# A change to a kernel

A Trainium2 kernel in raw Bass. Each change is traced through the code before it is run; then its result is given, and at the end why.

## The inputs

From the reference program:

~~~python
kernel_name = 'mk_sandwich_d1_jaxref_r4_190b6e'
_drawn_inputs = setup_inputs
def setup_inputs(seed: int=0):
    np.random.seed(seed)
    _w = jnp.asarray
    def _L0_attn_setup():
        import jax, jax.numpy as jnp
        import numpy as np
        H = 16
        def rotate_half(x):
            x1 = x[..., ::2]
            x2 = x[..., 1::2]
            return jnp.concatenate((-x2, x1), axis=-1)
        def rope_cache(n, hd):
            freqs = 10000.0 ** (-jnp.arange(0, hd, 2, dtype=jnp.float32) / hd)
            angles = jnp.arange(n, dtype=jnp.float32)[:, None] * freqs
            sin = jnp.sin(angles)
            cos = jnp.cos(angles)
            sin = jnp.stack([sin, sin], axis=-1).reshape(n, hd)
            cos = jnp.stack([cos, cos], axis=-1).reshape(n, hd)
            return (sin, cos)
        key = jax.random.key(seed)
        k1, k2, k3 = jax.random.split(key, 3)
        dim, inner = (256, 256)
        x = jax.random.normal(k1, (2, 512, dim), dtype=jnp.float32)
        w_qkv = jax.random.normal(k2, (dim, 3 * inner), dtype=jnp.float32) * dim ** (-0.5)
        w_out = jax.random.normal(k3, (inner, dim), dtype=jnp.float32) * inner ** (-0.5)
        b_out = jnp.zeros((dim,), dtype=jnp.float32)
        return {'x': x, 'w_qkv': w_qkv, 'w_out': w_out, 'b_out': b_out}
    _L0_attn_in = _L0_attn_setup()
    def _L0_ffn_setup():
        import jax, jax.numpy as jnp
        import numpy as np
        TOP_K = 2
        key = jax.random.key(seed)
        ks = jax.random.split(key, 7)
        B, L, D, H, E, S = (2, 512, 256, 128, 16, 512)
        s = lambda fan_in: (1.0 / np.sqrt(fan_in)).astype(np.float32)
        return {'x': jax.random.normal(ks[0], (B, L, D), jnp.float32), 'gate_w': jax.random.normal(ks[1], (E, D), jnp.float32) * s(D), 'w1': jax.random.normal(ks[2], (E, H, D), jnp.float32) * s(D), 'w2': jax.random.normal(ks[3], (E, D, H), jnp.float32) * s(H), 'sfc1': jax.random.normal(ks[4], (S, D), jnp.float32) * s(D), 'sfc2': jax.random.normal(ks[5], (S, D), jnp.float32) * s(D), 'sfc3': jax.random.normal(ks[6], (D, S), jnp.float32) * s(S)}
    _L0_ffn_in = _L0_ffn_setup()
    _d = {'L0_attn_x': _L0_attn_in['x'], 'L0_attn_w_qkv': _L0_attn_in['w_qkv'], 'L0_attn_w_out': _L0_attn_in['w_out'], 'L0_attn_b_out': _L0_attn_in['b_out'], 'L0_ffn_gate_w': _L0_ffn_in['gate_w'], 'L0_ffn_w1': _L0_ffn_in['w1'], 'L0_ffn_w2': _L0_ffn_in['w2'], 'L0_ffn_sfc1': _L0_ffn_in['sfc1'], 'L0_ffn_sfc2': _L0_ffn_in['sfc2'], 'L0_ffn_sfc3': _L0_ffn_in['sfc3']}
    _x0 = _d['L0_attn_x']
    _d['L0_attn_x'] = jax.random.normal(jax.random.fold_in(jax.random.key(seed), 1), (8, 512, 256), dtype=_x0.dtype)
    del _x0
    return _d
def setup_inputs(seed=0):
    import zlib
    import numpy as np
    out = dict(_drawn_inputs(seed))
    spreads = {'L0_attn_b_out': (0.0, 0.1)}
    factors = {}
    for name, (base, spread) in spreads.items():
        noise = np.random.default_rng([zlib.crc32(name.encode()), seed]).standard_normal(out[name].shape)
        drawn = base * np.exp(spread * noise) if base else spread * noise
        out[name] = jnp.asarray(drawn.astype(out[name].dtype))
    for name, factor in factors.items():
        out[name] = (out[name] * factor).astype(out[name].dtype)
    return out
~~~

## The kernel

This version passes the check below. Parts that the changes do not touch are left out, as marked.

~~~python
import concourse.bass as bass
from concourse import mybir
from contextlib import ExitStack
B, N, D, H, HD = 8, 512, 256, 16, 16
P = 128
QT = N // P
DC = D // P
GH = 4
NG = H // GH
EPS = 1e-5
F32 = mybir.dt.float32
F32R = mybir.dt.float32r
ALU = mybir.AluOpType
ACT = mybir.ActivationFunctionType
AX = mybir.AxisListType
def later(count):
    return not isinstance(count, int) or count > 0
def attention(nc, ctx, x_in, w_qkv, cos_in, sin_in, ident_in, rows_in, X, O, ident, ident_r):
    def sb(name, shape, dt=F32):
        return ctx.enter_context(nc.sbuf_tensor(name, shape, dt))
    def ps(name, shape):
        return ctx.enter_context(nc.psum_tensor(name, shape, F32))
    def sem(name):
        return ctx.enter_context(nc.semaphore(name))
    w_hi = sb("w_hi", [P, DC, 3 * D], F32R)
    w_lo = sb("w_lo", [P, DC, 3 * D], F32R)
# ... lines 27 to 32 stand in the diff
    vareps = sb("vareps", [P, QT])
    rstd = sb("rstd", [P, QT])
    xt_hi = sb("xt_hi", [P, DC, N], F32R)
    xt_lo = sb("xt_lo", [P, DC, N], F32R)
    qk_raw = [sb(f"qk_raw{i}", [P, 2 * D]) for i in range(2)]
    scratch = sb("scratch", [P, QT * D])
    xn = scratch[:, :].rearrange("p (t d) -> p t d", d=D)
    rope_a, rope_b = scratch[:, 0:2 * D], scratch[:, 2 * D:4 * D]
    qk = [sb(f"qk{i}", [P, QT, 2 * D]) for i in range(2)]
    v_aug = [sb(f"v_aug{i}", [P, QT, H, 2 * HD]) for i in range(2)]
    turned_hi = [sb(f"turned_hi{k}", [P, N], F32R) for k in "qk"]
    turned_lo = [sb(f"turned_lo{k}", [P, N], F32R) for k in "qk"]
    q_st = [sb(f"q_st{i}", [P, 4, N], F32R) for i in range(3)]
    k_st = [sb(f"k_st{i}", [P, 4, N], F32R) for i in range(3)]
    probs_all = sb("probs", [P, 4, 2, N])
# ... lines 48 to 56 stand in the diff
    score = ps("score", [P, 2, N])
    ring = [ps(f"ring{i}", [P, 2, N]) for i in range(2)]
    av = ps("av", [P, N])
    misc = ps("misc", [P, N])
# ... lines 61 to 68 stand in the diff
        sem(x) for x in "qk_ps qk_out v_ps v_done rope_part rope_part_v rope_sum qk_done".split())
    turn_ps, high_done, low_done, nat_ps, max_done, nm_hi, nm_done = (
        sem(x) for x in "turn_ps high_done low_done nat_ps max_done nm_hi nm_done".split())
    mt_ps, mt_done, sc_ps, exp_done, av_ps, ot_done, nt_ps, rden_done, on_done = (
        sem(x) for x in "mt_ps mt_done sc_ps exp_done av_ps ot_done nt_ps rden_done on_done".split())
    stored, placed = ([sem(f"{x}{k}") for k in "qk"] for x in ("stored", "placed"))
    max_placed = [sem(f"max_placed{i}") for i in range(2)]
    x_v = x_in.rearrange("b (t p) d -> p (b t) d", p=P)
    w_v = w_qkv.rearrange("(c p) n -> p c n", p=P)
# ... lines 78 to 85 stand in the diff
    def av_at(G, r):
        if r % 2:
# ... lines 88 to 120 stand in the diff
        heads = lambda x: x.rearrange("p (h d) -> p h d", d=HD)
        src = heads(qk_raw[t % 2][:, :])
        c = cos[:, t, :].unsqueeze(1).broadcast_to([P, 2 * H, HD])
        engine.tensor_tensor(heads(a), src, c, ALU.mult).then_inc(done, 1)
        for half in range(2):
            cols = slice(8 * half, 8 * half + 8)
            engine.tensor_tensor(heads(b)[:, :, cols], src[:, :, 1 - half::2],
                                 sin[:, t, cols].unsqueeze(1).broadcast_to([P, 2 * H, 8]), ALU.mult).then_inc(done, 1)
    def wait_placed(engine, J, kind):
        engine.wait_ge(placed[kind], 16 * 6 * (J + 1))
# ... lines 131 to 138 stand in the diff
        sp.dma_start(ident[:, :], ident_in).then_inc(tables, 16)
        sp.dma_start(cos[:, :, :], cos_in.rearrange("(t p) d -> p t d", p=P)).then_inc(tables, 16)
        sp.dma_start(sin[:, :, :], sin_in.rearrange("(t p) d -> p t d", p=P)).then_inc(tables, 16)
        for b in range(1, B):
            sp.dma_start(X[:, b * QT:(b + 1) * QT, :], x_v[:, b * QT:(b + 1) * QT, :]).then_inc(x_rest, 16)
        fill = rows_in.rearrange("(n s p) d -> n p s d", n=FILLS, p=P)
        def store(J, kind):
            for part, (src, done) in enumerate(((turned_hi, high_done), (turned_lo, low_done))):
                sp.wait_ge(done, J * 2 + kind + 1)
                sp.dma_start(turned[J % 2, kind, part], src[kind][:, :].bitcast(F32)).then_inc(stored[kind], 16)
        def place(J, kind):
            sp.wait_ge(stored[kind], 32 * (J + 1))
            if J >= 3:
                sp.wait_ge(sc_ps, (J - 3) * 32 + 32)
            st = (q_st, k_st)[kind][J % 3]
            for off, part in ((0, 0), (16, 1 - kind), (32, kind)):
                heads = turned[J % 2, kind, part].rearrange("(h a d) n -> a d h n", a=2, d=HD)
                for a in range(2):
                    sp.dma_start(st[64 * a + off:64 * a + off + HD, :, :].bitcast(F32), heads[a]).then_inc(placed[kind], 16)
        def place_maxima(G):
            sp.wait_ge(mt_done, G + 1)
            for p in range(2):
                for a in range(2):
                    i = 2 * p + a
# ... lines 163 to 178 stand in the diff
        sp.wait_ge(filled, 16 * FILLS)
# ... lines 180 to 197 stand in the diff
                pool.wait_ge(xn_done, b * QT)
            nc.gpsimd.tensor_tensor(rstd[:, :], vareps[:, :], halves[:, :], ALU.pow).then_inc(rstd_done, 1)
        def rope(b, t, elsewhere=2):
            n = b * QT + t
            pool.wait_ge(qk_out, n + 1)
            if n > 0:
                pool.wait_ge(qk_done, n)
            if b > 1 and t == 0:
                pool.wait_ge(turn_ps, (b - 1) * QT)
            if t == 0 and b > 0:
                pool.wait_ge(xt_ps, (b + 1) * DC)
# ... lines 209 to 226 stand in the diff
                act.wait_ge(xt_ps, b * DC + n + 1)
                if b > 0 and n == 0:
                    act.wait_ge(v_ps, b * 2)
                nc.scalar.copy(xt_hi[:, n, :], bank[:, :]).then_inc(xth_done, 1)
            if what == "qk":
                act.wait_ge(qk_ps, b * QT + n + 1)
                if b * QT + n > 1:
                    act.wait_ge(qk_done, b * QT + n - 1)
                nc.scalar.copy(qk_raw[n % 2][:, :], bank[:, :]).then_inc(qk_out, 1)
            if what == "v":
                act.wait_ge(v_ps, b * 2 + n + 1)
                if b > 1 and n == 0:
                    act.wait_ge(av_ps, (b - 1) * NG * QT)
                nc.scalar.copy(v_aug[b % 2][:, 2 * n:2 * n + 2, :, 0:HD].rearrange("p t h d -> p (t h) d"),
                               bank[:, :].rearrange("p (h d) -> p h d", d=HD)).then_inc(v_done, 1)
        def misc_job(what, Gm, p):
            if what == "turn":
                act.wait_ge(turn_ps, Gm * 2 + p + 1)
                if Gm > 0:
                    act.wait_ge(stored[p], 32 * Gm)
                nc.scalar.copy(turned_hi[p][:, :], misc[:, :]).then_inc(high_done, 1)
            elif what == "m":
                act.wait_ge(mt_ps, Gm + 1)
# ... lines 250 to 256 stand in the diff
            if G > 0:
                act.wait_ge(nt_ps, G)
            nc.scalar.copy(o_t[:, :], av[:, :]).then_inc(ot_done, 1)
        act.wait_ge(tables, 48)
# ... lines 261 to 267 stand in the diff
            if G >= 0:
                R = G * 8 + r
                before = G * QT + r // 2 - 1
                if before > 0:
                    act.wait_ge(av_ps, before)
                for a in range(2):
                    act.wait_ge(sc_ps, R * 2 + a + 1)
                    nc.scalar.activation(probs[r // 2 % 2][r % 2][:, a, :], score[:, a, :], ACT.Exp,
                                         scale=HD ** -0.5).then_inc(exp_done, 1)
            if r == 1 and G > 0:
                out_job(G - 1)
            if misc_at(G, r):
                misc_job(*misc_at(G, r))
        out_job(NGT - 1)
    def vector_engine(dve):
        def norm_stats(b, t):
            dve.sem_inc(held, 1)
            nc.vector.bn_stats(stats[:, t, :], X[:, b * QT + t, :]).then_inc(stats_done, 1)
        def norm_aggregate(b):
            dve.wait_ge(stats_done, b * QT + QT)
            dve.sem_inc(held, 1)
            for t in range(QT):
                nc.vector.bn_aggr(meanvar[:, t, :], stats[:, t, :]).then_inc(aggr_done, 1)
            dve.wait_ge(aggr_done, b * QT + QT)
            nc.vector.tensor_scalar_add(vareps[:, :], meanvar[:, :, 1], EPS).then_inc(var_done, 1)
# ... lines 293 to 300 stand in the diff
                                    ALU.subtract, ALU.mult).then_inc(xn_done, 1)
        def xt_low(b, c, bank=misc):
            dve.wait_ge(xth_done, b * DC + c + 1)
            nc.vector.tensor_tensor(xt_lo[:, c, :], bank[:, :], xt_hi[:, c, :].bitcast(F32),
                                    ALU.subtract).then_inc(xtl_done, 1)
        def turned_low(J, kind):
            dve.wait_ge(high_done, J * 2 + kind + 1)
            nc.vector.tensor_tensor(turned_lo[kind][:, :], misc[:, :], turned_hi[kind][:, :].bitcast(F32),
                                    ALU.subtract).then_inc(low_done, 1)
# ... lines 310 to 337 stand in the diff
                O[:, b * QT:(b + 1) * QT, g * GH * HD:(g + 1) * GH * HD].rearrange("p t (i j) -> p t i j", i=GH),
                view[:, :, 0:HD].rearrange("p (t i) j -> p t i j", t=QT),
                rden[:, :].rearrange("p (t i) -> p t i", t=QT).unsqueeze(3).broadcast_to([P, QT, GH, HD]),
                ALU.mult).then_inc(on_done, 1)
        dve.wait_ge(x_first, 16)
        for t in range(QT):
            norm_stats(0, t)
        norm_aggregate(0)
        dve.wait_ge(w_hi_done, 2)
        nc.vector.tensor_tensor(w_lo[:, :, :], w_raw[:, :, :], w_hi[:, :, :].bitcast(F32),
                                ALU.subtract).then_inc(w_split, 1)
        for t in range(QT):
# ... lines 350 to 355 stand in the diff
            pa, pb = (probs[1][0][:, i, :] for i in range(2))
            rope_products(nc.vector, t, pa, pb, rope_part_v)
            dve.wait_ge(rope_part_v, (t // 2 + 1) * 3)
            nc.vector.tensor_tensor(qk[0][:, t, :], pa, pb, ALU.add).then_inc(rope_sum, 1)
# ... lines 360 to 383 stand in the diff
                norm_aggregate(norm_at(G))
            if norm_at(G) is not None and r == 6:
                for t in range(QT):
                    norm_apply(norm_at(G), t)
    def tensor_engine(pe):
        def a_job(b, what, n, bank=misc):
            if what == "xt":
                if n == 0:
                    pe.wait_ge(xn_done, b * QT + QT)
                for t in range(QT):
                    last = nc.tensor.transpose(bank[:, t * P:(t + 1) * P], xn[:, t, n * P:(n + 1) * P], ident[:, :])
                last.then_inc(xt_ps, 1)
                return
            if what == "qk":
# ... lines 398 to 402 left out
            terms = [(k, t, c, x, w) for k, t in enumerate(tiles) for c in range(DC)
                     for x, w in ((xt_lo, w_hi), (xt_hi, w_lo), (xt_hi, w_hi))]
            for j, (k, t, c, x, w) in enumerate(terms):
                last = nc.tensor.matmul(bank[:, k * width:(k + 1) * width], x[:, c, t * P:(t + 1) * P], w[:, c, cols],
                                        start=j == 0, stop=j == len(terms) - 1, skip_group_check=True)
            last.then_inc(qk_ps if what == "qk" else v_ps, 1)
        def misc_free(job):
            if job not in MISC_BEFORE:
                pe.wait_ge(qk_out, QT)
                return
            what, Gm, n = MISC_BEFORE[job]
            if what == "turn":
# ... lines 415 to 420 stand in the diff
                pe.wait_ge(qk_out, Gm * QT + n + 1)
            else:
                pe.wait_ge(v_done, Gm * 2 + n + 1)
        def misc_job(job):
            what, Gm, p = job
            misc_free(job)
            if what == "turn":
                b, half = Gm // 2, Gm % 2
                pe.wait_ge(qk_done, b * QT + QT)
                for t in range(QT):
                    last = nc.tensor.transpose(misc[:, t * P:(t + 1) * P], qk[b % 2][:, t, (2 * p + half) * P:(2 * p + half + 1) * P],
# ... lines 432 to 459 stand in the diff
                                        start=True, stop=True)
            last.then_inc(nat_ps, 1)
        def scores(G, p, kt, a):
            R = G * 8 + kt * 2 + p
            if kt == 0 and a == 0:
                pe.wait_ge(max_placed[G % 2], 64 * (G // 2 + 1))
# ... lines 466 to 468 left out
            rows = slice(64 * a, 64 * a + 64)
            nc.tensor.matmul(score[:, a, :], k[rows, kt * P:(kt + 1) * P], q[rows, :], start=True, stop=True).then_inc(sc_ps, 1)
        def attend(G, kt):
            b, g = G // NG, G % NG
            pe.wait_ge(exp_done, G * 16 + kt * 4 + 4)
            if kt == 0:
                pe.wait_ge(v_done, b * 2 + 2)
                if G > 0:
                    pe.wait_ge(ot_done, G)
            for i in range(GH):
# ... lines 479 to 493 stand in the diff
            if job == DC:
                pe.wait_ge(w_split, 1)
                pe.wait_ge(xtl_done, DC)
            elif job > DC:
                what_before, n_before = A_JOBS[job - 2]
# ... lines 499 to 518 stand in the diff
S = 512
SC = S // P
U32 = mybir.dt.uint32
TILES = 2 * NT + E
class Chain:
    def __init__(self, engine, semaphore, per):
        self.engine, self.semaphore, self.per, self.round, self.n = engine, semaphore, per, 0, 0
# ... lines 526 to 531 left out
def for_rows(engine, row):
    row(0)
    with engine.Fori(1, B) as b:
# ... lines 535 to 549 left out
def feed_forward(nc, ctx, w_out, b_out, gate_t, experts_t, iota_in, upper_in, steps_in, rows128_in, rows_in, rows_out, out, X, O, ident):
    def sb(name, shape, dt=F32):
        return ctx.enter_context(nc.sbuf_tensor(name, shape, dt))
    def sem(name):
        return ctx.enter_context(nc.semaphore(name))
# ... lines 555 to 558 left out
    CHUNK = ALL // B
    weights = sb("weights", [P, ALL // P, 2, P], F32R)
    iota = sb("iota", [P, E])
    rows128 = sb("rows128", [P, NT])
    halves = sb("halves32", [P, QT])
    ids = sb("ids", [P, NT, 2])
    wts = sb("wts", [P, NT, 2])
    owner_i = sb("owner_i", [1, TILES], mybir.dt.int32)
    slots_i = sb("slots_i", [P, NT, 2], U32)
    def three(out_ap, pieces, first=True, last=True):
        k = 0
        for st, mv in pieces:
            for a, b in ((st[1], mv[0]), (st[0], mv[1]), (st[0], mv[0])):
# ... lines 572 to 574 left out
    def three_acc(out_ap, st, mv, start, stop):
        for k, (a, b) in enumerate(((st[1], mv[0]), (st[0], mv[1]), (st[0], mv[0]))):
# ... lines 577 to 586 left out
    def in_row(b):
        return not isinstance(b, int) or 0 <= b < B
    def row_steps(engine, step):
        for s in range(4):
            step(s)
        with engine.Fori(4, B - 1) as s:
            step(s)
        for s in range(B - 1, B + 3):
            step(s)
    with ExitStack() as sub:
# ... lines 597 to 599 left out
        small_in, small_hi, small_lo = (psem(x) for x in "small_in small_hi small_lo".split())
        raw_in, raw_hi, raw_lo = ([psem(f"{x}{h}") for h in range(2)] for x in ("raw_in", "raw_hi", "raw_lo"))
        flat_s, ta_s, ha_s, la_s, proj_s, bn1_s, ag1_s, var1_s, pow1_s, nmr1_s = (
            psem(x) for x in "flat ta ha la proj bn1 ag1 var1 pow1 nmr1".split())
        z_s, x1_s, bn2_s, ag2_s, var2_s, pow2_s, nmr2_s = (psem(x) for x in "z x1 bn2 ag2 var2 pow2 nmr2".split())
        x2_s, tc_s, keep_s, hc_s, lc_s, gate_s, lt_s, lg_s, chain_s, gap_s, ratio_s, route_s = (
            psem(x) for x in "x2 tc keep hc lc gate lt lg chain gap ratio route".split())
# ... lines 607 to 611 left out
        raw = [sbt(f"raw{h}", [P, n * P]) for h, (b0, n) in enumerate(PORTIONS)]
# ... lines 613 to 615 left out
        ta_hi, ta_lo, tc_hi, tc_lo = (sbt(x, [P, DC, N], F32R) for x in ("ta_hi", "ta_lo", "tc_hi", "tc_lo"))
# ... lines 617 to 635 left out
        def sync(sp):
            sp.dma_start(small_raw[:, 0:GW], w_out).then_inc(small_in, 16)
            sp.dma_start(small_raw[:, GW:BIAS], gate_t).then_inc(small_in, 16)
            sp.dma_start(small_raw[:, BIAS:], b_out[None, :].broadcast_to([P, D])).then_inc(small_in, 16)
            sp.dma_start(iota[:, :], iota_in).then_inc(small_in, 16)
            sp.dma_start(rows128[:, :], rows128_in).then_inc(small_in, 16)
            def step(s):
                if in_row(s):
                    for h, (b0, n) in enumerate(PORTIONS):
                        if later(s):
                            sp.wait_ge(raw_lo[h], s)
                        sp.dma_start(raw[h][:, :], experts_t[:, bass.ds(s * CHUNK + b0 * P, n * P)]).then_inc(raw_in[h], 16)
            row_steps(sp, step)
        def gpsimd(pool):
            nc.gpsimd.memset(halves[:, :], -0.5).then_inc(halves_s, 1)
            pool.wait_ge(halves_s, 1)
            def step(s):
# ... lines 653 to 666 left out
                if in_row(s):
                    for h in range(2):
                        pool.wait_ge(raw_hi[h], s + 1)
                        nc.gpsimd.tensor_tensor(portion(s, h, 1), raw[h][:, :].rearrange("p (a r) -> p a r", r=P),
                                                portion(s, h, 0).bitcast(F32), ALU.subtract).then_inc(raw_lo[h], 1)
            row_steps(pool, step)
        def scalar(act):
            def split(s, h):
                act.wait_ge(raw_in[h], (s + 1) * 16)
                nc.scalar.copy(portion(s, h, 0), raw[h][:, :].rearrange("p (a r) -> p a r", r=P)).then_inc(raw_hi[h], 1)
# ... lines 677 to 727 left out
        def vector(dve):
# ... lines 729 to 744 left out
            def step(s):
                if in_row(s):
                    for c in range(DC):
                        dve.wait_ge(ha_s, s * DC + c + 1)
                        nc.vector.tensor_tensor(ta_lo[:, c, :], bank_a[c][:, :], ta_hi[:, c, :].bitcast(F32), ALU.subtract).then_inc(la_s, 1)
                e = s - 3
                if in_row(e):
# ... lines 752 to 758 left out
                    nc.vector.tensor_tensor(gap[:, :], top[:, :, 1], top[:, :, 0], ALU.subtract).then_inc(gap_s, 1)
# ... lines 760 to 764 left out
                if in_row(b):
                    dve.wait_ge(z_s, b * QT + QT)
                    nc.vector.tensor_tensor(tiles_of(X, b), tiles_of(X, b), tiles_of(O, b), ALU.add).then_inc(x1_s, 1)
                b = s - 2
                if in_row(b):
                    for c in range(DC):
                        dve.wait_ge(hc_s, b * DC + c + 1)
                        nc.vector.tensor_tensor(tc_lo[:, c, :], bank_c[c][:, :], tc_hi[:, c, :].bitcast(F32), ALU.subtract).then_inc(lc_s, 1)
# ... lines 773 to 797 left out
            nc.vector.tensor_tensor(small_l[:, :], small_raw[:, :], small_h[:, :].bitcast(F32), ALU.subtract).then_inc(small_lo, 1)
            row_steps(dve, step)
        def tensor(pe):
            def transposes(banks, src, sem):
                for c in range(DC):
                    for t in range(QT):
                        last = nc.tensor.transpose(banks[c][:, t * P:(t + 1) * P], src[:, t, c * P:(c + 1) * P], ident[:, :])
                    last.then_inc(sem, 1)
# ... lines 806 to 857 left out
    def shared_expert(stack, name, b0, moved_s, counted_s):
        (flat_s, tr_s, hi_s, lo_s, a_s, g_s, silu_s, h_s, hh_s, hl_s, y_s, out_s) = (
            stack.enter_context(nc.semaphore(f"{name}_{x}")) for x in "flat tr hi lo a g silu h hh hl y out".split())
# ... lines 861 to 867 left out
        class Steps:
# ... lines 869 to 895 left out
            def low(dve, r):
                for c in range(DC):
                    dve.wait_ge(hi_s, r * DC + c + 1)
                    nc.vector.tensor_tensor(t_lo[:, c, :], bank_t[c][:, :], t_hi[:, c, :].bitcast(F32), ALU.subtract).then_inc(lo_s, 1)
# ... lines 900 to 904 left out
            def hidden_low(dve, r, n):
                dve.wait_ge(hh_s, r * SC + n + 1)
                nc.vector.tensor_tensor(h_lo[n % 2][:, :], silu[n % 2][:, :], h_hi[n % 2][:, :].bitcast(F32), ALU.subtract).then_inc(hl_s, 1)
# ... lines 908 to 948 left out
    with ExitStack() as sub:
        psem = lambda name: sub.enter_context(nc.semaphore(name))
        sbt = lambda name, shape, dt=F32: sub.enter_context(nc.sbuf_tensor(name, shape, dt))
        in_s, hot_s, const_s, pe_s, chain_s, place_s, moved_s, row_s = (psem("s_" + x) for x in "in hot const pe chain place moved row".split())
# ... lines 953 to 963 left out
        place = sbt("place", [P, NT, E])
# ... lines 965 to 971 left out
        def sync(sp):
            sp.dma_start(upper[:, :], upper_in).then_inc(in_s, 16)
            sp.dma_start(steps[:, :], steps_in[0:1, :]).then_inc(in_s, 16)
            sp.wait_ge(in_s, 32)
# ... lines 976 to 998 left out
        def vector(dve):
# ... lines 1000 to 1022 left out
            nc.vector.tensor_tensor(passed[:, :, :], steps[:, :].unsqueeze(2).broadcast_to([1, TILES, E]), end[es][0:1, :].unsqueeze(1).broadcast_to([1, TILES, E]), ALU.is_ge).then_inc(hot_s, 1)
# ... lines 1024 to 1054 left out
    with ExitStack() as sub:
        psem = lambda name: sub.enter_context(nc.semaphore(name))
        sbt = lambda name, shape, dt=F32: sub.enter_context(nc.sbuf_tensor(name, shape, dt))
        (xt_s, xhi_s, xlo_s, h_s, pre_s, silu_s, gt_s, ghi_s, glo_s, y_s, yb_s) = (
            psem("m_" + x) for x in "xt xhi xlo h pre silu gt ghi glo y yb".split())
        load_s = [psem(f"m_load{i}") for i in range(4)]
        store_s = [psem(f"m_store{i}") for i in range(2)]
        rows = [sbt(f"m_rows{i}", [P, 2, D]) for i in range(4)]
# ... lines 1063 to 1083 left out
        def sync(sp):
            def load(two, j, round_):
                if later(round_):
                    sp.wait_ge(xt_s, (two - 3) * 2)
                sp.dma_start(rows[j][:, :, :], in_v[bass.ds(two, 1)].rearrange("a p f d -> p (a f) d")).then_inc(load_s[j], 16)
# ... lines 1089 to 1093 left out
        def gpsimd(pool):
            def store(four, half):
                pool.wait_ge(yb_s, four * 4 + 4)
                pool.dma_start(out_v[bass.ds(four, 1)].rearrange("a p f d -> p (a f) d"), y[half][:, :, :]).then_inc(store_s[half], 16)
# ... lines 1098 to 1100 left out
            for half in range(2):
                pool.wait_ge(store_s[half], 16 * (TILES // 8))
        def scalar(act):
            def step(s, i, eight):
# ... lines 1105 to 1114 left out
                if valid(s - 4):
                    j = (i - 4) % 8
                    before = eight if j < 4 else eight - 1
                    act.wait_ge(y_s, s - 3)
                    if j % 4 == 0 and later(before):
                        act.wait_ge(store_s[j // 4], before * 16)
# ... lines 1121 to 1127 left out
        def vector(dve):
            def step(s, i, eight):
                if valid(s):
                    dve.wait_ge(xhi_s, s + 1)
                    nc.vector.tensor_tensor(x_lo[i % 2][:, :], bank_x[i % 2][:, :], x_hi[i % 2][:, :].bitcast(F32), ALU.subtract).then_inc(xlo_s, 1)
# ... lines 1133 to 1183 left out
    with ExitStack() as sub:
# ... lines 1185 to 1219 left out
        def scalar(act):
            def normalise(b):
                act.wait_ge(nmr_s, b + 1)
                for t in range(QT):
                    nc.scalar.activation(one(O, b * QT + t), one(O, b * QT + t), ACT.Identity,
                                         bias=nmr[:, t:t + 1], scale=rstd[:, t:t + 1]).then_inc(z_s, 1)
# ... lines 1226 to 1324 left out
def transformer_layer(nc, x, w_qkv, w_out, b_out, gate_t, experts_t, cos, sin, ident_in, iota,
                      upper, steps, rows128, rows_in, rows_out, out):
    with ExitStack() as ctx:
        X = ctx.enter_context(nc.sbuf_tensor("X", [P, NT, D], F32))
        O = ctx.enter_context(nc.sbuf_tensor("O", [P, NT, D], F32))
        ident = ctx.enter_context(nc.sbuf_tensor("identity", [P, P], F32))
# ... lines 1331 to 1338 left out
def kernel(L0_attn_x, L0_attn_w_qkv, L0_attn_w_out, L0_attn_b_out, L0_ffn_gate_w, L0_ffn_w1, L0_ffn_w2,
# ... lines 1340 to 1343 left out
    def rows(a):
# ... lines 1345 to 1380 left out
~~~

## The check

Each version is built for the chip and then run in the instruction-level simulator with its race detector on. The run must end, and the outputs must be finite and agree with the reference within bounds. A version can fail by a data race, a semaphore race, a deadlock, NaN or inf, wrong values, a read of memory that it has not written, or a refusal by the build. The simulator fills memory that was never written with NaN and refuses most reads of bytes that still belong to an earlier tile. The race detector takes semaphore waits and drains, with what follows from them, as order. Queue order serves between TensorE's matmuls and transposes, except in the row-tile case below; on another engine it does not order a compute instruction's write after an earlier compute instruction's read, whatever the distance. It also counts as data races, when nothing orders them, two engines on one PSUM bank and 32-partition quadrant, reads included; two matmuls from different row tiles of one tiling mode into one bank and quadrant; and two Pool instructions in which different Q7 cores both read or both write the same 16 partitions, the cores being counted from each operand's start partition. A wait on an engine's compute instruction covers its earlier compute instructions. Most reads of SBUF or PSUM bytes last written under another tensor's name are refused, padding included.

## Change 1, to the kernel above

~~~diff
--- before.py
+++ after.py
@@ -27,6 +27,8 @@
     cos = sb("cos", [P, QT, HD])
     sin = sb("sin", [P, QT, HD])
     halves = sb("halves", [P, QT])
+    one_rows = sb("one_rows", [HD, N])
+    zero_rows = sb("zero_rows", [HD, N])
     zero = sb("zero", [P, D])
     stats = sb("stats", [P, QT, 6])
     meanvar = sb("meanvar", [P, QT, 2])
@@ -48,9 +50,9 @@
     probs = [[probs_all[:, 2 * k + p, :, :] for p in range(2)] for k in range(2)]
     w_raw = probs_all[:, 0:2, :, :].rearrange("p a b n -> p (a b n)")[:, 0:DC * 3 * D].rearrange("p (c n) -> p c n", c=DC)
     turned = nc.dram_tensor("turned", (2, 2, 2, P, N), F32, kind="Internal").ap()
-    negmax = [sb(f"negmax{i}", [P, 2, QT, 2]) for i in range(2)]
-    parts = sb("parts", [P, QT, 2, 2, 2])
-    part_r = sb("part_r", [P, QT, 2, 2], F32R)
+    negmax = [sb(f"negmax{i}", [P, QT, GH]) for i in range(2)]
+    parts = sb("parts", [P, QT * GH, 2])
+    part_r = sb("part_r", [P, QT * GH], F32R)
     max_rows = sb("max_rows", [2 * GH, N], F32R)
     o_t = sb("o_t", [P, N])
     rden = sb("rden", [P, QT * GH])
@@ -61,8 +63,8 @@
     held = sem("held")
     zero_done, filled, x_first, x_rest, w_loaded, tables = (
         sem(x) for x in "zero_done filled x_first x_rest w_loaded tables".split())
-    w_hi_done, w_split, consts, ones_v, stats_done, aggr_done = (
-        sem(x) for x in "w_hi_done w_split consts ones_v stats_done aggr_done".split())
+    w_hi_done, w_split, consts, rows_set, ones_v, stats_done, aggr_done = (
+        sem(x) for x in "w_hi_done w_split consts rows_set ones_v stats_done aggr_done".split())
     var_done, rstd_done, xn_done, xt_ps, xth_done, xtl_done = (
         sem(x) for x in "var_done rstd_done xn_done xt_ps xth_done xtl_done".split())
     qk_ps, qk_out, v_ps, v_done, rope_part, rope_part_v, rope_sum, qk_done = (
@@ -78,8 +80,8 @@
     NGT = B * NG
     FILLS = 20
     LEAD = 14
-    ROUNDS = [(G, r) for G in range(-4, NGT) for r in range(8) if (G, r) >= (-4, 6)]
-    TAIL = (NGT, 0)
+    ROUNDS = [(G, r) for G in range(-5, NGT) for r in range(8)]
+    TAIL = [(NGT, r) for r in range(4)]
     def natural_at(G, r):
         n = G * 8 + r + LEAD
         return (n // 8, n // 4 % 2, n % 4) if 0 <= n < NGT * 8 else None
@@ -88,33 +90,33 @@
             return None
         Ga, kt = (G, r // 2 - 1) if r else (G - 1, QT - 1)
         return (Ga, kt) if 0 <= Ga < NGT else None
-    def normalised_at(G, r):
-        return G - 1 if r == 3 and G > 0 else None
     A_JOBS = [("xt", 0), ("xt", 1), ("qk", 0), ("qk", 1), ("qk", 2), ("v", 0), ("qk", 3), ("v", 1)]
-    A_LEAD = 7
-    A_TURN = [("xt", 0), ("xt", 1), ("qk", 0), ("qk", 1), ("qk", 2), ("qk", 3), ("v", 0), ("v", 1)]
-    def turn_at(G):
-        J = G // 2 + 2
-        return J if G % 2 == 0 and J < NGT // 2 else None
+    FIRST = {(-5, 1): ("turn", 0, 0), (-5, 4): ("turn", 0, 1), (-5, 6): ("turn", 1, 0), (-4, 0): ("turn", 1, 1),
+             (-2, 2): ("xt", 1, 0), (-2, 4): ("xt", 1, 1), (-2, 6): ("qk", 1, 0), (-1, 0): ("qk", 1, 1),
+             (-1, 4): ("qk", 1, 2), (-1, 6): ("qk", 1, 3), (0, 5): ("turn", 2, 0), (0, 7): ("turn", 2, 1),
+             (1, 0): ("turn", 3, 0), (1, 2): ("turn", 3, 1), (0, 4): None, (0, 6): None, (1, 1): ("xt", 2, 0), (1, 4): ("xt", 2, 1),
+             (1, 6): ("qk", 2, 0), (2, 0): ("qk", 2, 1), (2, 2): ("qk", 2, 2), (2, 4): ("qk", 2, 3), (3, 1): None,
+             (3, 2): ("turn", 4, 0)}
+    STEADY = {(0, 0): ("turn", 1), (0, 1): ("v", 0), (0, 2): ("v", 1), (0, 4): ("xt", 0), (0, 6): ("xt", 1),
+              (1, 1): ("qk", 0), (1, 6): ("qk", 1), (2, 0): ("qk", 2), (2, 4): ("qk", 3),
+              (3, 1): ("turn", 0), (3, 4): ("turn", 0), (3, 6): ("turn", 1)}
     def misc_at(G, r):
         if r == 3:
             return ("m", G + 1, 0) if 0 <= G + 1 < NGT else None
-        if r in (6, 7):
-            return ("turn", turn_at(G), r - 6) if turn_at(G) is not None else None
-        if r in (1, 5):
-            what, n = A_TURN[(G + A_LEAD) % NG * 2 + r // 4]
-            job = what, (G + A_LEAD) // NG, n
-            return job if 1 <= job[1] < B else None
-        return None
-    MISC = [(G, r, misc_at(G, r)) for G, r in ROUNDS if misc_at(G, r)]
+        if (G, r) in FIRST:
+            return FIRST[G, r]
+        if r == 5:
+            return ("n", G - 1, 0) if G > 0 else None
+        if (G % NG, r) not in STEADY:
+            return None
+        what, n = STEADY[G % NG, r]
+        if what == "turn":
+            b = (G + 5) // NG
+            return (what, 2 * b + n, int((G % NG, r) in ((0, 0), (3, 4)))) if 2 <= b < B else None
+        b = {"v": G + 4, "xt": G + 8, "qk": G // NG * NG + 8}[what] // NG
+        return (what, b, n) if (1 if what == "v" else 2) <= b < B else None
+    MISC = [(G, r, misc_at(G, r)) for G, r in ROUNDS if misc_at(G, r)] + [(NGT, 1, ("n", NGT - 1, 0))]
     MISC_BEFORE = {now[2]: before[2] for before, now in zip(MISC, MISC[1:])}
-    RING = []
-    for G, r in ROUNDS + [(NGT, r) for r in range(4)]:
-        if natural_at(G, r):
-            RING.append(("nat", natural_at(G, r)))
-        if normalised_at(G, r) is not None:
-            RING.append(("n", normalised_at(G, r)))
-    RING_AT = {use: i for i, use in enumerate(RING)}
     def number(Gn, p, t):
         return Gn * 8 + p * 4 + t
     def rope_products(engine, t, a, b, done):
@@ -131,8 +133,8 @@
     def operands(G, p):
         return (st[G // 2 % 3][:, G % 2 * 2 + p, :] for st in (q_st, k_st))
     def norm_at(G):
-        b = (G + A_LEAD + 1) // NG
-        return b if (G + A_LEAD + 1) % NG == 0 and 2 <= b < B else None
+        b = (G + 9) // NG
+        return 2 if G == 0 else b if G % NG == 3 and 3 <= b < B else None
     def sync_engine(sp):
         sp.dma_start(X[:, 0:QT, :], x_v[:, 0:QT, :]).then_inc(x_first, 16)
         sp.dma_start(w_raw[:, :, :], w_v).then_inc(w_loaded, 16)
@@ -163,16 +165,38 @@
                     sp.dma_start(q_st[G // 2 % 3][64 * a + 48:64 * a + 50, G % 2 * 2 + p, :].bitcast(F32),
                                  max_rows[2 * i:2 * i + 2, :].bitcast(F32)).then_inc(max_placed[G % 2], 16)
         sp.wait_ge(consts, 1)
-        for G in range(-4, NGT):
-            J = (G + 3) // 2
-            turning = G % 2 and J < NGT // 2
-            if turning:
-                for kind in range(2):
-                    store(J, kind)
+        for i in range(3):
+            for st, rows in ((q_st, zero_rows), (k_st, one_rows)):
+                for a in range(2):
+                    sp.dma_start(st[i][64 * a + 48:64 * a + 64, :, :].bitcast(F32),
+                                 rows[:, :].unsqueeze(1).broadcast_to([HD, 4, N])).then_inc(rows_set, 16)
+        sp.wait_ge(rows_set, 16 * 12)
+        for J in range(2):
+            for kind in range(2):
+                store(J, kind)
+                place(J, kind)
+        for G in range(-1, NGT):
+            J = G // 2 + 2
+            if G == 0:
+                store(2, 0)
+            if G == 1:
+                store(2, 1)
+                place(2, 0)
+                place(2, 1)
+                store(3, 0)
+                store(3, 1)
+            if G % NG == 3 and 3 < (G + 5) // 2 < NGT // 2:
+                store((G + 5) // 2, 0)
+                store((G + 5) // 2, 1)
+            loading = G > 0 and G % 2 == 0 and J < NGT // 2
+            if loading:
                 place(J, 0)
+            if G % NG == 0 and G > 0 and J + 1 < NGT // 2:
+                store(J + 1, 0)
+                store(J + 1, 1)
             if 0 <= G + 1 < NGT:
                 place_maxima(G + 1)
-            if turning:
+            if loading:
                 place(J, 1)
             if 0 <= G < FILLS:
                 sp.dma_start(fill[G], zero[:, :].unsqueeze(1).broadcast_to([P, fill.shape[2], D])).then_inc(filled, 16)
@@ -180,18 +204,12 @@
     def gpsimd_engine(pool):
         nc.gpsimd.memset(halves[:, :], -0.5)
         nc.gpsimd.memset(zero[:, :], 0.0).then_inc(zero_done, 1)
+        nc.gpsimd.memset(zero_rows[:, :], 0.0)
+        nc.gpsimd.memset(one_rows[:, :], 1.0).then_inc(consts, 1)
         for i in range(2):
             last = nc.gpsimd.memset(v_aug[i][:, :, :, :], 1.0)
         last.then_inc(ones_v, 1)
-        for st in q_st + k_st:
-            last = nc.gpsimd.memset(st[:, :, :].bitcast(F32), 0.0)
-        last.then_inc(zero_done, 1)
-        pool.wait_ge(zero_done, 2)
-        for st in k_st:
-            for a in range(2):
-                last = nc.gpsimd.memset(st[64 * a + 32:64 * a + 64, :, :].bitcast(F32), 1.0)
-        last.then_inc(consts, 1)
-        pool.wait_ge(consts, 1)
+        pool.wait_ge(ones_v, 1)
         def row_scale(b):
             pool.wait_ge(var_done, b + 1)
             if b > 0:
@@ -209,18 +227,36 @@
             rope_products(nc.gpsimd, t, rope_a, rope_b, rope_part)
             pool.wait_ge(rope_part, (n - elsewhere) * 3 + 3)
             nc.gpsimd.tensor_tensor(qk[b % 2][:, t, :], rope_a, rope_b, ALU.add).then_inc(qk_done, 1)
+        def max_split(Gn):
+            maxima = negmax[Gn % 2][:, :, :].rearrange("p t i -> p (t i)")
+            pool.wait_ge(max_done, Gn * 8 + 8)
+            if Gn > 0:
+                pool.wait_ge(mt_ps, Gn)
+            nc.gpsimd.tensor_copy(part_r[:, :], maxima).then_inc(nm_hi, 1)
+            pool.wait_ge(nm_hi, Gn + 1)
+            nc.gpsimd.tensor_copy(parts[:, :, 0], part_r[:, :].bitcast(F32)).then_inc(nm_done, 1)
+            nc.gpsimd.tensor_tensor(parts[:, :, 1], maxima, part_r[:, :].bitcast(F32), ALU.subtract).then_inc(nm_done, 1)
         pool.wait_ge(tables, 48)
         row_scale(0)
         for t in (0, 2):
             rope(0, t, t // 2)
         row_scale(1)
-        for G in range(-4, NGT):
-            b, turn = (G + A_LEAD) // NG, (G + A_LEAD) % NG
+        for G in range(-1, NGT):
+            if G == -1:
+                rope(1, 0)
+                rope(1, 1)
+            if G + 1 < NGT:
+                max_split(G + 1)
             if norm_at(G) is not None:
                 row_scale(norm_at(G))
-            if turn in (1, 2) and 1 <= b < B:
-                for t in (2 * turn - 2, 2 * turn - 1):
-                    rope(b, t)
+            if G == -1:
+                rope(1, 2)
+                rope(1, 3)
+            b = G // NG + 2
+            if G > 0 and G % NG in (1, 2) and b < B:
+                for t in range(QT):
+                    if (t >= (1 if b == 2 else 2)) == (G % NG == 2):
+                        rope(b, t)
     def scalar_engine(act):
         def a_job(b, what, n, bank=misc):
             if what == "xt":
@@ -250,7 +286,7 @@
                 if Gm > 0:
                     act.wait_ge(max_placed[(Gm - 1) % 2], 64 * ((Gm - 1) // 2 + 1))
                 nc.scalar.copy(max_rows[:, :], misc[0:2 * GH, :]).then_inc(mt_done, 1)
-            else:
+            elif what != "n":
                 a_job(Gm, what, p)
         def out_job(G):
             act.wait_ge(av_ps, G * QT + QT)
@@ -261,7 +297,7 @@
         nc.scalar.copy(ident_r[:, :], ident[:, :]).then_inc(w_hi_done, 1)
         act.wait_ge(w_loaded, 16)
         nc.scalar.copy(w_hi[:, :, :], w_raw[:, :, :]).then_inc(w_hi_done, 1)
-        act.wait_ge(consts, 1)
+        act.wait_ge(ones_v, 1)
         for job, (what, n) in enumerate(A_JOBS):
             a_job(0, what, n, (misc, av)[job % 2])
         for G, r in ROUNDS:
@@ -293,8 +329,8 @@
         def norm_apply(b, t):
             if t == 0:
                 dve.wait_ge(rstd_done, b + 1)
-                if b > 1:
-                    dve.wait_ge(qk_done, (b - 1) * QT)
+                if b > 0:
+                    dve.wait_ge(qk_done, b * QT)
                 if b > 0:
                     dve.wait_ge(xt_ps, b * DC)
             nc.vector.tensor_scalar(xn[:, t, :], X[:, b * QT + t, :], meanvar[:, t, 0:1], rstd[:, t:t + 1],
@@ -310,28 +346,15 @@
         def row_max(Gn, p, t):
             dve.wait_ge(nat_ps, number(Gn, p, t) + 1)
             if t == 0 and p == 0 and Gn > 1:
-                dve.wait_ge(nm_done, Gn - 1)
-            nc.vector.tensor_reduce(negmax[Gn % 2][:, p, t, :], ring[RING_AT["nat", (Gn, p, t)] % 2][:, :, :], AX.X, ALU.max,
+                dve.wait_ge(nm_done, (Gn - 1) * 2)
+            nc.vector.tensor_reduce(negmax[Gn % 2][:, t, 2 * p:2 * p + 2], ring[t % 2][:, :, :], AX.X, ALU.max,
                                     negate=True).then_inc(max_done, 1)
-        def max_split(Gn):
-            dve.wait_ge(max_done, number(Gn, 1, QT - 1) + 1)
-            if Gn > 0:
-                dve.wait_ge(mt_ps, Gn)
-            for p in range(2):
-                last = nc.vector.tensor_copy(part_r[:, :, p, :], negmax[Gn % 2][:, p, :, :])
-            last.then_inc(nm_hi, 1)
-            dve.wait_ge(nm_hi, Gn + 1)
-            for p in range(2):
-                nc.vector.tensor_copy(parts[:, :, p, :, 0], part_r[:, :, p, :].bitcast(F32))
-                last = nc.vector.tensor_tensor(parts[:, :, p, :, 1], negmax[Gn % 2][:, p, :, :], part_r[:, :, p, :].bitcast(F32),
-                                               ALU.subtract)
-            last.then_inc(nm_done, 1)
         def normalise(Gn):
             b, g = Gn // NG, Gn % NG
             dve.wait_ge(nt_ps, Gn + 1)
             if Gn > 0:
                 dve.wait_ge(on_done, Gn)
-            view = ring[RING_AT["n", Gn] % 2][:, 0, :].rearrange("p (t i) -> p t i", i=2 * HD)
+            view = misc[:, :].rearrange("p (t i) -> p t i", i=2 * HD)
             nc.vector.reciprocal(rden[:, :], view[:, :, HD]).then_inc(rden_done, 1)
             dve.wait_ge(rden_done, Gn + 1)
             nc.vector.tensor_tensor(
@@ -350,6 +373,10 @@
             norm_apply(0, t)
         for c in range(DC):
             xt_low(0, c, (misc, av)[c])
+        dve.wait_ge(x_rest, 16 * (B - 1))
+        for t in range(QT):
+            norm_stats(1, t)
+        norm_aggregate(1)
         dve.wait_ge(tables, 48)
         for t in (1, 3):
             dve.wait_ge(qk_out, t + 1)
@@ -360,24 +387,21 @@
             dve.wait_ge(rope_sum, t // 2 + 1)
             dve.wait_ge(qk_done, t)
             dve.sem_inc(qk_done, 1)
-        dve.wait_ge(x_rest, 16 * (B - 1))
-        for t in range(QT):
-            norm_stats(1, t)
-        norm_aggregate(1)
-        for t in range(QT):
-            norm_apply(1, t)
-        for G, r in ROUNDS + [(NGT, r) for r in range(4)]:
+        for G, r in ROUNDS + TAIL:
             before = misc_at(G, r - 1) if r else misc_at(G - 1, 7)
+            if (G, r) == (NGT, 2):
+                before = "n", NGT - 1, 0
             if before and before[0] == "xt":
                 xt_low(*before[1:])
             if before and before[0] == "turn":
                 turned_low(*before[1:])
             if natural_at(G, r):
                 row_max(*natural_at(G, r))
-            if r == 2 and 0 <= G + 1 < NGT:
-                max_split(G + 1)
-            if normalised_at(G, r) is not None:
-                normalise(normalised_at(G, r))
+            if before and before[0] == "n":
+                normalise(before[1])
+            if (G, r) == (-4, 1):
+                for t in range(QT):
+                    norm_apply(1, t)
             if norm_at(G) is not None and r < 4:
                 norm_stats(norm_at(G), r)
             if norm_at(G) is not None and r == 4:
@@ -415,6 +439,8 @@
                 pe.wait_ge(low_done, Gm * 2 + n + 1)
             elif what == "m":
                 pe.wait_ge(mt_done, Gm + 1)
+            elif what == "n":
+                pe.wait_ge(on_done, Gm + 1)
             elif what == "xt":
                 pe.wait_ge(xtl_done, Gm * DC + n + 1)
             elif what == "qk":
@@ -432,28 +458,26 @@
                                                ident[:, :])
                 last.then_inc(turn_ps, 1)
             elif what == "m":
-                pe.wait_ge(nm_done, Gm + 1)
+                pe.wait_ge(nm_done, Gm * 2 + 2)
                 for t in range(QT):
                     last = nc.tensor.transpose(misc[0:2 * GH, t * P:(t + 1) * P],
-                                               parts[:, t, :, :, :].rearrange("p a b c -> p (a b c)"), ident[:, :])
+                                               parts[:, t * GH:t * GH + GH, :].rearrange("p i c -> p (i c)"), ident[:, :])
                 last.then_inc(mt_ps, 1)
+            elif what == "n":
+                pe.wait_ge(ot_done, Gm + 1)
+                for t in range(QT):
+                    last = nc.tensor.transpose(misc[:, t * P:(t + 1) * P], o_t[:, t * P:(t + 1) * P], ident[:, :])
+                last.then_inc(nt_ps, 1)
             else:
                 a_job(Gm, what, p)
-        def ring_free(use):
-            i = RING_AT[use]
-            if i >= 2:
-                what, which = RING[i - 2]
-                if what == "nat":
-                    pe.wait_ge(max_done, number(*which) + 1)
-                else:
-                    pe.wait_ge(on_done, which + 1)
         def natural_scores(Gn, p, t):
             if t == 0:
                 for kind in range(2):
                     wait_placed(pe, Gn // 2, kind)
-            ring_free(("nat", (Gn, p, t)))
+            if number(Gn, p, t) > 1:
+                pe.wait_ge(max_done, number(Gn, p, t) - 1)
             q, k = operands(Gn, p)
-            half = ring[RING_AT["nat", (Gn, p, t)] % 2]
+            half = ring[t % 2]
             for a in range(2):
                 rows = slice(64 * a, 64 * a + 48)
                 last = nc.tensor.matmul(half[:, a, :], q[rows, t * P:(t + 1) * P], k[rows, :],
@@ -479,15 +503,7 @@
                 last = nc.tensor.matmul(av[32 * i:32 * i + 32, :], v_aug[b % 2][:, kt, g * GH + i, :],
                                         probs[kt % 2][i // 2][:, i % 2, :], start=kt == 0, stop=kt == QT - 1)
             last.then_inc(av_ps, 1)
-        def turn_back(Gn):
-            pe.wait_ge(ot_done, Gn + 1)
-            ring_free(("n", Gn))
-            half = ring[RING_AT["n", Gn] % 2]
-            for t in range(QT):
-                last = nc.tensor.transpose(half[:, 0, t * P:(t + 1) * P], o_t[:, t * P:(t + 1) * P], ident[:, :])
-            last.then_inc(nt_ps, 1)
         pe.wait_ge(w_hi_done, 2)
-        pe.wait_ge(consts, 1)
         pe.wait_ge(xn_done, QT)
         read_out = {"xt": xtl_done, "qk": qk_out, "v": v_done}
         for job, (what, n) in enumerate(A_JOBS):
@@ -499,20 +515,19 @@
                 if what_before != "xt":
                     pe.wait_ge(read_out[what_before], n_before + 1)
             a_job(0, what, n, (misc, av)[job % 2])
-        for G, r in ROUNDS + [TAIL]:
+        for G, r in ROUNDS:
             if 0 <= G < NGT:
                 scores(G, r % 2, r // 2, 0)
             if natural_at(G, r):
                 natural_scores(*natural_at(G, r))
             if 0 <= G < NGT:
                 scores(G, r % 2, r // 2, 1)
-            if normalised_at(G, r) is not None:
-                turn_back(normalised_at(G, r))
             if av_at(G, r):
                 attend(*av_at(G, r))
             if misc_at(G, r):
                 misc_job(misc_at(G, r))
-        turn_back(NGT - 1)
+        attend(NGT - 1, QT - 1)
+        misc_job(("n", NGT - 1, 0))
     return sync_engine, gpsimd_engine, scalar_engine, vector_engine, tensor_engine
 NT = B * QT
 E, HID = 16, 128
~~~

### Trace

1. The diff, hunk by hunk.
 - New SBUF `one_rows` and `zero_rows`, [16,512] each, 4 KiB per partition together.
 - `negmax`, `parts` and `part_r` are relaid as (t, i).
 - New semaphore `rows_set`.
 - `ROUNDS` starts at (-5,0); new `TAIL`; `misc_at` is replaced by `FIRST` and `STEADY`; job "n" moves from the ring to `misc`; `RING` goes.
 - `norm_at` is redefined.
 - SP fills rows 48..63 of `q_st` and `k_st` by 12 DMAs, stores and places J=0 and J=1 up front, and has a new loop of stores and places.
 - Pool loses the `q_st`/`k_st` memsets and gains `max_split` and a new rope order.
 - ACT waits on `ones_v`; DVE moves norm 1 and loses `max_split`; PE moves turn-back to `misc` and drops `ring_free`.

2. Constant rows. `one_rows` carries `.then_inc(consts, 1)`; the `zero_rows` memset is earlier on Pool, so SP's `wait_ge(consts, 1)` covers both, and also `zero`. The loop issues 3*2*2 = 12 DMAs, and `wait_ge(rows_set, 16 * 12)` takes them all. `place` writes offsets 0, 16 and 32 of 16 rows each, so rows 0..47 of each half; `rows_set` fills 48..63; maxima rewrite 48..49 of q afterwards. Every row that `scores` reads (64 per half) has a writer. Closed.

3. `max_split` on Pool. All operands are SBUF and start at partition 0, so cores match. `part_r` for Gn is written after earlier Pool reads of it; is that order held? `pool.wait_ge(mt_ps, Gn)` follows PE's `wait_ge(nm_done, Gm * 2 + 2)` for Gn-1, which covers both readers. `negmax[Gn % 2]` is rewritten after `nm_done` (Gn-1)*2, which is exactly two increments for each of groups 0..Gn-2. The maxima row order 2i, 2i+1 with i = 2p+a matches the old layout. Held.

4. Ring. `ring[t % 2]` with number n waits `max_done` n-1, which is the use two earlier; 4 is even, so parity runs on across p. Closed by that wait.

5. "n" in `misc`. At (G,5), PE waits `ot_done` G, given by ACT's `out_job(G - 1)` at r=1; the next misc job waits `on_done`. DVE normalises at r=6, since `before` is ("n", G-1, 0). The last one runs in `TAIL` at (NGT,2), after `attend(NGT-1, 3)`. The tuples of `MISC` are unique near the seam: (3,2) turn 4,0; (3,4) turn 4,1; (3,6) turn 5,0; (4,0) turn 5,1. No slip.

6. Start-up cycle? `norm_apply(1)` at (-4,1) waits `rstd_done` 2, from `row_scale(1)`, and `qk_done` 4 and `xt_ps` 2, both from batch 0. PE's xt 1 at (-2,2) follows. Pool's `rope(1,0)` needs `qk_out` 5, from (-2,6); `rope(1,1)` needs the job at (-1,0). `max_split(0)` then needs `max_done` 8, whose last scores are at (-1,1), before "m" at (-1,3). `rope(1,2)` needs (-1,4), after that. No circle there. Turn (2,0) at (0,5) wants `qk_done` 8, which Pool gives at its G=-1.

7. SP's places all share `placed[kind]`: six DMAs of 16 per (J, kind), and PE waits `placed[kind]` at 96*(J+1). Can place(1,0) be in flight while place(0,0) is? SP runs store(0,0), place(0,0), store(0,1), place(0,1), store(1,0), place(1,0). The gates for the last are `high_done` 3, `low_done` 3 and `stored[0]` 64.
 - `high_done` 3 comes from ACT's copy for turn (1,0), which waits `turn_ps` 3 and `stored[0]` 32.
 - PE issues turn (1,0) at (-5,6), after `low_done` 2 and `qk_done` 4.
 - PE's first `wait_placed` is in `natural_scores(0,0,0)`: n = G*8 + r + 14 = 0 gives (-2,2), long after turn (1,1) at (-4,0).
 None of these gates waits on `placed`.

8. Does something else finish place(0,0) first? `place` itself waits only on `stored` and, for J >= 3, on `sc_ps`. `store` waits only on `high_done` and `low_done`. SP's program order remains, but the Trainium skill's DMA page says that completion is not FIFO per issuing engine, and that two DMAs in flight on one semaphore can let an earlier target pass on the later one's increments; it asks for one semaphore per in-flight slot. So twelve DMAs may stand on `placed[0]`, 192 in all, when PE waits for 96. Increments of place(1,0) can meet that wait while part of place(0,0) has not landed.

9. Did the old code have the same overlap? There turn (1, .) was at (-2,6) and (-2,7), after PE had passed `wait_placed(0)` at (-2,2). store(1,0) needs `high_done` from that turn, so place(1,0) was issued only after 96 had been reached. For J=2 and 3: the old turn 3 was at (2,6), after the wait for J=2 (Gn=4, n=32) at (2,2). The order came through PE each time, and the new schedule removes it.

10. Middle trip. New turns for J=3 are at (1,0) and (1,2). SP at G=1 does place(2,0), place(2,1), store(3,0), store(3,1); at G=2 it does place(3,0), gated by `sc_ps` 32, which is the end of G=1's scores. PE waits `placed[0]` 288 at (2,2), after that gate opens. `place_maxima(2)` between them waits `mt_done` only. The overlap recurs. At G=4, place(4,0) is gated by `sc_ps` 64, the end of G=3, while PE's wait for J=3 (Gn=6, n=48) is at (4,2). The same again.

11. The remaining DMA counts. `stored[kind]`: for J=0 and 1, each place waits for both stores before the next store of that kind. At G%4=3, SP stores J=4; place(4,0) waits it at G=4 before store(5,0) is issued. These hold. `max_placed` keeps its parity split. `turned[0]` is rewritten by store(2,0) after turn (2,0) at (0,5), which follows PE's waits on `placed`; that order leans on the ambiguous waits of step 8.

12. Weighing. The buffers, counts and new Pool work close. What does not close is `placed[kind]`: consecutive places on one semaphore with no wait between them and a target that either place's increments can meet. It holds on the first natural scores, before any later trouble. The same hole would also leave the `q_st` and `k_st` reads unordered with their writes, but the semaphore is the root and should be reported first. A pass remains possible if the checker counts one queue's DMAs as finishing in order. The forecast is a semaphore race.

Verdict before the run: it fails with a semaphore race (chance of passing: 27 in 100).

### Result

The version passed the check. It also gave the right result on a Trainium2 chip.

## Why change 1 passed

A near version failed with a data race:

~~~text
RaceCondition: Single-core race (core 0)
WRITE(scratch) without proper synchronization with prior op WRITE(scratch) which is DVE instruction #66, but this WRITE is only synchronized with DVE instructions through #63.
Prior Instruction I-2950 : DVE TensorScalarPtr wait:S[xt_ps]>=4 out=[dt.float32@scratch_set:[[1024, 128], [1, 256]]] in=[dt.float32@X_set+2048:[[8192, 128], [1, 256]], dt.float32@meanvar_set:[[8, 128], [1, 1]], dt.float32@rstd_set:[[4, 128], [1, 1]]] op0=AluOpType.subtract reverse0=False op1=AluOpType.mult reverse1=False apply_transpose=False is_tensor_scalar_addr=False is_scalar_tensor_tensor=False is_tensor_tensor_scan=False negate_second_output=False  update:S[xn_done]++1
[cut]
~~~

From that version to this one (the hunks that bear on the fault; 3 others are left out):

~~~diff
--- before.py
+++ after.py
@@ -133,5 +135,5 @@
     def norm_at(G):
         b = (G + 9) // NG
-        return b if G % NG == 3 and 2 <= b < B else None
+        return 2 if G == 0 else b if G % NG == 3 and 3 <= b < B else None
     def sync_engine(sp):
         sp.dma_start(X[:, 0:QT, :], x_v[:, 0:QT, :]).then_inc(x_first, 16)
@@ -327,6 +330,6 @@
             if t == 0:
                 dve.wait_ge(rstd_done, b + 1)
-                if b > 1:
-                    dve.wait_ge(qk_done, (b - 1) * QT)
+                if b > 0:
+                    dve.wait_ge(qk_done, b * QT)
                 if b > 0:
                     dve.wait_ge(xt_ps, b * DC)
~~~

The easiest place to break is `scratch`. `norm_apply` writes it as `xn`, while Pool's rope writes its products there as `rope_a` and `rope_b`. This change retimes both: the norms of batches 3 to 7 move one group earlier, still right after the previous batch's rope, and batch 2's norm stays at G=0, right after `rope(1, ...)` at G=-1.

One ordering line is `dve.wait_ge(qk_done, b * QT)` in `norm_apply`. For b=2 it asks for 8, so all of `rope(1, ...)` has finished. `norm_at` places the writes at (0,6) and puts Pool's `row_scale(2)`, whose `rstd_done` they also wait for, after `rope(1, 3)`. In the other direction, `rope(2, 0)` waits `xt_ps` at 6, after PE has read `xn`.

The near version waited for `(b - 1) * QT` = 4 and normalised batch 2 at G=-1, where, in the Pool order printed above, `rope(1, 2)` and `rope(1, 3)` still follow `row_scale(2)`. Its message names a `norm_apply` with `xt_ps` at 4, so b=2, as the earlier writer of `scratch`. The later write is cut from the message, but Pool's rope is the only other writer of `scratch`, and `rope(2, 0)` waits `xt_ps` at 6, so it must be a rope product of batch 1. The deciding rule, that two engines' writes to the same bytes need an order, comes from the message and the check.

The `placed` waits hold as well. On SP each `place(J, 0)` precedes `store(J + 1, 0)`, and `place(J + 1, 0)` waits for that store's full count. The same holds for kind 1, except that `store(5, 1)`, `store(7, 1)` and so on to `store(15, 1)` are issued before `place(4, 1)`, `place(6, 1)` and so on. There `place(5, 1)` follows `place_maxima(7)`, whose `mt_done` 8 comes after PE has passed the `placed` waits for J=4 at (6,2); the later ones follow in the same way.

The trace in hindsight. Step 8 went wrong: "Increments of place(1,0) can meet that wait while part of place(0,0) has not landed". It treated `stored` at 64 as proof of the store alone. `store(1,0)` follows `place(0,0)` on SP and moves 128 partitions, hence uses 16 engines. By the Trainium skill's DMA page, each engine's semaphore write lands only after every earlier write of that engine. The full count therefore shows that `place(0,0)` has landed.

Step 10's recurrence, step 11's "ambiguous waits" and step 12's "with no wait between them" fall with it: `store(3,0)` follows `place(2,0)`, and `store(4,0)` follows `place(3,0)`. Step 9 is right that the order through PE goes for `placed[0]` at J=1 and from J=3 on, but the stores take its place; for kind 1 that order remains from J=2 on, through `mt_done`. How the checker itself orders these DMAs is not shown.

No step tested the `scratch` alias. Step 6 used `qk_done` 4 for batch 1 only to look for a cycle. Setting `rope_a, rope_b = scratch[...]` beside the changed `qk_done` target would have shown the real risk.

To carry over. When a change moves stages that share an aliased buffer, recount the semaphore target against every use of the previous batch. Before calling a shared DMA semaphore ambiguous, check whether a later full-count DMA on the same queue and all 16 engines already proves the earlier ones landed.
